# A change to a kernel

A Trainium2 kernel in raw Bass. Each change is traced through the code before it is run; then its result is given, and at the end why.

## The inputs

From the reference program:

~~~python
kernel_name = 'mk_xattn_ffn_d1_seqx_r8_6cf414'
~~~

The reference program's inputs, by name, type and shape:

~~~text
x: float32 [2, 512, 128]
ctx_1024: float32 [2, 77, 128]
L0_xattn_Wq: float32 [128, 128]
L0_xattn_bq: float32 [128]
L0_xattn_Wk: float32 [128, 128]
L0_xattn_bk: float32 [128]
L0_xattn_Wv: float32 [128, 128]
L0_xattn_bv: float32 [128]
L0_ffn_gate_w: float32 [128, 8]
L0_ffn_gate_b: float32 [8]
L0_ffn_w1: float32 [8, 128, 512]
L0_ffn_b1: float32 [8, 512]
L0_ffn_w2: float32 [8, 512, 128]
L0_ffn_b2: float32 [8, 128]
~~~

## The kernel

This version passes the check below. Parts that the changes do not touch are left out, as marked.

~~~python
from contextlib import ExitStack
import concourse.bass as bass
from concourse import mybir
F32 = mybir.dt.float32
BF16 = mybir.dt.bfloat16
F16 = mybir.dt.float16
U32 = mybir.dt.uint32
I32 = mybir.dt.int32
ALU = mybir.AluOpType
ACT = mybir.ActivationFunctionType
AX_X = mybir.AxisListType.X
P = 128
EPS = 1e-5
LOG_TINY = -87.33654
BIG = 4096.0
def xattn_moe_kernel(nc, x, ctx_in, Wq, bq, Wk, bk, Wv, bv, gate_w, gate_b, w1, b1, w2, b2, out):
    B, SQ, D = x.shape
    SKV = ctx_in.shape[1]
    E, _, H = w1.shape
    N = B * SQ
    I = SQ // P
    T = B * I
    S = E - 1
    J = S + T
    C = H // P
    SCALE = 1.0 / float(D) ** 0.5
    EXT = D + E
    ROW = EXT + 2
    RING = 8
    LOG_I, LOG_T, LOG_SQ = (n.bit_length() - 1 for n in (I, T, SQ))
    assert D == P and H == C * P and SKV <= P and B == 2 and E == 8 and T == S + 1
    assert (I, T, SQ) == (1 << LOG_I, 1 << LOG_T, 1 << LOG_SQ)
    rows_dram = nc.dram_tensor("token_rows", [N, ROW], F32).ap()
    with ExitStack() as ctx:
        def sb(name, shape, dt=F32):
            return ctx.enter_context(nc.sbuf_tensor(name, shape, dt))
        def sem(name):
            return ctx.enter_context(nc.semaphore(name))
        bank = [ctx.enter_context(nc.psum_tensor(f"bank{i}", [P, 512], F32)) for i in range(8)]
        x_sb = sb("x_sb", [P, B, I, EXT])
        ctx_sb = sb("ctx_sb", [SKV, B, D])
        wq_sb, wk_sb, wv_sb = sb("wq_sb", [P, D]), sb("wk_sb", [P, D]), sb("wv_sb", [P, D])
# ... lines 43 to 46 left out
        w2_sb = sb("w2_sb", [P, S, C, D])
        b1_sb, b1T = sb("b1_sb", [E * C, P]), sb("b1T", [P, E, C])
        w1_more, w2_more = sb("w1_more", [P, T, H]), sb("w2_more", [P, T, C, D])
        b1_more, b2_more = sb("b1_more", [P, T, C]), sb("b2_more", [P, T, D])
        ident = sb("ident", [P, P])
        centre = sb("centre", [P, P])
        before = sb("before", [P, P], BF16)
# ... lines 54 to 68 left out
        bq_share = sb("bq_share", [P, 1])
        vT, v_sb = sb("vT", [P, B, SKV]), sb("v_sb", [SKV, B, EXT])
        stats, mv, varp, rstd = sb("stats", [P, T, 6]), sb("mv", [P, T, 2]), sb("varp", [P, T]), sb("rstd", [P, T])
        std = sb("std", [P, T])
        shift, mean_n = sb("shift", [P, T]), sb("mean_n", [P, T])
        xn, xT = sb("xn", [P, B, I, D]), sb("xT", [P, B, I, P])
        p_sb, pn_sb = sb("p_sb", [P, B, I, SKV]), sb("pn_sb", [P, B, I, SKV])
        smax, nsmax, ssum, sinv = (sb(n, [P, B, I]) for n in ("smax", "nsmax", "ssum", "sinv"))
        pT = sb("pT", [SKV, B, I, P])
        rows = sb("rows", [P, B, I, ROW])
        stats2, mv2, varp2, rstd2 = (sb("stats2", [P, T, 6]), sb("mv2", [P, T, 2]), sb("varp2", [P, T]),
# ... lines 80 to 110 left out
        ctx_loaded, wq_loaded, wk_loaded, wv_loaded = (sem(n) for n in (
            "ctx_loaded", "wq_loaded", "wk_loaded", "wv_loaded"))
        bk_loaded, gate_loaded, experts_loaded, b1_loaded = (sem(n) for n in (
            "bk_loaded", "gate_loaded", "experts_loaded", "b1_loaded"))
        bq_share_ready = sem("bq_share_ready")
        bq_loaded, gw_loaded, bv_col_loaded = sem("bq_loaded"), sem("gw_loaded"), sem("bv_col_loaded")
        b2_loaded = sem("b2_loaded")
        pool_chain, dve_chain = sem("pool_chain"), sem("dve_chain")
        ident_ready, consts_ready, centre_ready, ones_bf_ready, ones_row_ready, warm_ready = (sem(n) for n in (
            "ident_ready", "consts_ready", "centre_ready", "ones_bf_ready", "ones_row_ready", "warm_ready"))
        ctxT_ps, wqT_ps, kT_ps, sw_ps, vT_ps, v_ps, gwc_ps = (sem(n) for n in (
            "ctxT_ps", "wqT_ps", "kT_ps", "sw_ps", "vT_ps", "v_ps", "gwc_ps"))
        ctxT_ready, wqT_ready, kT_ready, gwc_ready, score_w_ready, vT_ready, v_ready = (sem(n) for n in (
            "ctxT_ready", "wqT_ready", "kT_ready", "gwc_ready", "score_w_ready", "vT_ready", "v_ready"))
        var_ready, rstd_ready, shift_ready = sem("var_ready"), sem("rstd_ready"), sem("shift_ready")
        act_xn_ready, dve_xn_ready, xT_ps, xT_ready = sem("act_xn_ready"), sem("dve_xn_ready"), sem("xT_ps"), sem("xT_ready")
        s_ps, max_ready, p_ready, pT_ps, pT_ready = (sem(n) for n in (
            "s_ps", "max_ready", "p_ready", "pT_ps", "pT_ready"))
        pn_ready, x1_ps, stats_ready = sem("pn_ready"), sem("x1_ps"), sem("stats_ready")
        xg_ready, x1_ready, zd_ready, ez_ready = (sem(n) for n in ("xg_ready", "x1_ready", "zd_ready", "ez_ready"))
        pick_ready, weight_ready, esum_ready = sem("pick_ready"), sem("weight_ready"), sem("esum_ready")
        lo_f_ready, away_ready, act_hot_ready = sem("lo_f_ready"), sem("away_ready"), sem("act_hot_ready")
        lo_ready, pool_hot_ready, means_ready = sem("lo_ready"), sem("pool_hot_ready"), sem("means_ready")
        chosen_ready, rank_ps, hot_ready, slot_ps = (sem(n) for n in (
            "chosen_ready", "rank_ps", "hot_ready", "slot_ps"))
        rows_ready, rows_stored = sem("rows_ready"), sem("rows_stored")
        src_ready, dst_ready, table_ready = sem("src_ready"), sem("dst_ready"), sem("table_ready")
        gathered = [sem(f"gathered{k}") for k in range(RING)]
        more_loaded = [sem(f"more_loaded{k}") for k in range(T)]
        late_stored = [sem(f"late_stored{j}") for j in range(T, J)]
        xs_ready, xsT_ps, xsT_ready, y_ps, y_ready, y_stored = (sem(n) for n in (
            "xs_ready", "xsT_ps", "xsT_ready", "y_ps", "y_ready", "y_stored"))
        xb2_ready = sem("xb2_ready")
        act_h_ps, act_h_ready, dve_h_ps, dve_h_ready = (sem(n) for n in (
            "act_h_ps", "act_h_ready", "dve_h_ps", "dve_h_ready"))
        x_dram = x.rearrange("b (p i) d -> b p i d", i=I)
        rows_store = rows_dram.rearrange("(p t) c -> p t c", t=T)
        out_dram = out.rearrange("b s d -> (b s) d")
        s_bank, pT_bank, xT_bank = [bank[0], bank[1]], [bank[2], bank[3]], [bank[6], bank[7]]
        def s_tile(b, i, n=SKV + E):
            return s_bank[b][:, i * (SKV + E):i * (SKV + E) + n]
        def x1_tile(b, i):
            return bank[4 + 2 * b + i // 2][:, (i % 2) * EXT:(i % 2 + 1) * EXT]
        def w1_of(j, c):
            return (w1_sb[:, j] if j < S else w1_more[:, j - S])[:, c * P:(c + 1) * P]
        def w2_of(j, c):
            return w2_sb[:, j, c, :] if j < S else w2_more[:, j - S, c, :]
        def b1_of(j, c):
            return b1T[:, j + 1, c:c + 1] if j < S else b1_more[:, j - S, c:c + 1]
        def b2_of(j):
            return b2_wide[:, j, :] if j < S else b2_more[:, j - S, :]
        xsT_bank = [bank[6], bank[0]]
        act_h_bank, dve_h_bank = [bank[4], bank[2]], [bank[5], bank[3]]
        y_bank = [bank[7], bank[1]]
        HALF = C // 2
        ACT_XN = 1
        POOL_HOT, ACT_HOT = 3, 2
        WARM = [28, 9, 0, 24, 0, 0, 0, 80, 44, 30, 2]
        def is_a_tile(eng, tiles, j):
            return eng.If(tiles > j)
        block = ctx.enter_context(nc.Block())
        @block.sync
        def _(sp):
            sp.dma_start(x_sb[:, 0, :, 0:D], x_dram[0]).then_inc(x_loaded[0], 16)
            sp.dma_start(x_sb[:, 1, :, 0:D], x_dram[1]).then_inc(x_loaded[1], 16)
            sp.dma_start(bk_sb[:, :], bk.rearrange("(d a) -> d a", a=1)).then_inc(bk_loaded, 16)
            sp.dma_start(bq_sb[:, :], bq.rearrange("(d a) -> d a", a=1)).then_inc(bq_loaded, 16)
            sp.dma_start(gw_sb[:, :], gate_w).then_inc(gw_loaded, 16)
            sp.dma_start(bv_col[:, :], bv.rearrange("(d a) -> d a", a=1)).then_inc(bv_col_loaded, 16)
            sp.dma_start(bv_sb[:, :], bv.rearrange("(a d) -> a d", a=1)).then_inc(wv_loaded, 16)
            sp.dma_start(gb_sb[:, :], gate_b.rearrange("(a e) -> a e", a=1).to_broadcast([P, E])).then_inc(gate_loaded, 16)
            sp.dma_start(b1_sb[:, :], b1.rearrange("e (c q) -> (e c) q", q=P)).then_inc(b1_loaded, 16)
            for lo_e, hi_e in ((1, E // 2), (E // 2, E)):
                sp.dma_start(w1_sb[:, lo_e - 1:hi_e - 1], w1[lo_e:hi_e].rearrange("e d h -> d e h")).then_inc(experts_loaded, 16)
                for e in range(lo_e, hi_e):
                    sp.dma_start(w2_sb[:, e - 1], w2[e].rearrange("(c p) d -> p c d", p=P)).then_inc(experts_loaded, 16)
            sp.dma_start(b2_wide[:, :, :], b2[1:].rearrange("e d -> (e d)").rearrange("(a f) -> a f", a=1)
                         .to_broadcast([P, S * D])).then_inc(b2_loaded, 16)
            for b in range(B):
                sp.wait_ge(x1_ready, 2 * (b + 1))
                sp.dma_start(rows_store[:, b * I:(b + 1) * I, 0:EXT], rows[:, b, :, 0:EXT]).then_inc(rows_stored, 16)
            sp.wait_ge(means_ready, B)
            sp.wait_ge(rows_ready, 1)
            sp.dma_start(rows_store[:, :, EXT:], rows[:, :, :, EXT:].rearrange("p b i c -> p (b i) c")).then_inc(rows_stored, 16)
            sp.wait_ge(table_ready, 1)
            tiles = sp.value_load(table[0:1, T:T + 1], min_val=T, max_val=J)
            def fetch_weights(k):
                e = sp.value_load(table[0:1, k:k + 1], min_val=0, max_val=E - 1)
                here = more_loaded[k]
                sp.dma_start(w1_more[:, k, :], w1[bass.ds(e, 1)].rearrange("e d h -> d (e h)")).then_inc(here, 16)
                sp.dma_start(w2_more[:, k], w2[bass.ds(e, 1)].rearrange("e (c p) d -> p (e c) d", p=P)).then_inc(here, 16)
                sp.dma_start(b1_more[:, k, :], b1T[:, bass.ds(e, 1), :].rearrange("p e c -> p (e c)")).then_inc(here, 16)
                sp.dma_start(b2_more[:, k, :], b2[bass.ds(e, 1)].to_broadcast([P, D])).then_inc(here, 16)
            sp.wait_ge(gathered[1], 16)
# ... lines 205 to 215 left out
        def _(pool):
            made = [0]
            def step(ins):
                made[0] += 1
                ins.then_inc(pool_chain, 1)
            step(pool.memset(ident[:, :], 0.0))
            pool.memset(ones_bf[:, :], 1.0).then_inc(ones_bf_ready, 1)
            pool.wait_ge(pool_chain, 1)
            pool.affine_select(out=ident[:, :], in_=ident[:, :], compare_op=ALU.not_equal, fill=1.0, base=0,
                               pattern=[[-1, P]], channel_multiplier=1).then_inc(ident_ready, 1)
            step(pool.memset(centre[:, :], -1.0 / D))
# ... lines 227 to 235 left out
            def inverse_root(src, dst, b, at):
                pool.wait_ge(var_ready, at)
                t = slice(b * I, (b + 1) * I)
                pool.tensor_tensor(dst[:, t], src[:, t], half[:, :], ALU.pow).then_inc(rstd_ready, 1)
# ... lines 240 to 258 left out
            pool.wait_ge(esum_ready, 1)
            pool.tensor_tensor(rows[:, :, :, EXT + 1], weighted[:, :].rearrange("p (b i) -> p b i", b=B),
                               inv_esum[:, :].rearrange("p (b i) -> p b i", b=B), ALU.mult).then_inc(rows_ready, 1)
            pool.wait_ge(lo_ready, 1)
            for t in range(T - POOL_HOT, T):
                ins = pool.tensor_scalar(lo_hot[:, t, :], lo_iota[:, :], lo[:, t:t + 1], None, ALU.is_equal)
            ins.then_inc(pool_hot_ready, 1)
            def gather(j):
                pool.indirect_dma_start(gat[:, j, :], None, rows_dram,
                                        bass.IndirectOffsetOnAxis(src_row[:, j:j + 1], 0)).then_inc(gathered[j % RING], 16)
            def scatter(j):
                pool.wait_ge(y_ready, j + 1)
                pool.indirect_dma_start(out_dram, bass.IndirectOffsetOnAxis(dst_row[:, j:j + 1], 0), y_sb[:, j, :], None,
                                        bounds_check=N - 1, oob_is_err=False).then_inc(
                                            y_stored if j < T else late_stored[j - T], 16)
# ... lines 274 to 276 left out
                gather(j)
            pool.wait_ge(table_ready, 1)
            tiles = pool.value_load(table[0:1, T:T + 1], min_val=T, max_val=J)
            pool.wait_ge(dst_ready, 1)
            def gather_ahead(j):
                pool.wait_ge(gathered[j % RING], 16 * (j // RING))
                gather(j)
            for j in range(J):
                ahead = j + RING
                if ahead < T:
                    gather_ahead(ahead)
                elif ahead < J:
                    with pool.If(tiles > ahead):
                        gather_ahead(ahead)
                if j < T:
                    scatter(j)
                else:
                    with pool.If(tiles > j):
                        scatter(j)
        @block.scalar
        def _(act):
            act.wait_ge(warm_ready, 1)
            act.activation(warm[:, :], warm[:, :], ACT.Exp)
            act.dma_start(ctx_sb[:, :, :], ctx_in.rearrange("b s d -> s b d")).then_inc(ctx_loaded, 16)
            act.dma_start(wk_sb[:, :], Wk).then_inc(wk_loaded, 16)
            act.dma_start(wq_sb[:, :], Wq).then_inc(wq_loaded, 16)
            act.dma_start(wv_sb[:, :], Wv).then_inc(wv_loaded, 16)
            act.wait_ge(ctxT_ps, 1)
            act.copy(ctxT[:, :, :], bank[0][:, 0:B * SKV].rearrange("p (b s) -> p b s", b=B)).then_inc(ctxT_ready, 1)
            act.wait_ge(bq_loaded, 16)
            act.mul(bq_share[:, :], bq_sb[:, :], 1.0 / D).then_inc(bq_share_ready, 1)
            act.wait_ge(kT_ps, 1)
            act.wait_ge(bk_loaded, 16)
            act.activation(kT[:, :, :], bank[2][:, 0:B * SKV].rearrange("p (b s) -> p b s", b=B), ACT.Identity,
                           bias=bk_sb[:, 0:1]).then_inc(kT_ready, 1)
            act.wait_ge(bq_share_ready, 1)
            act.wait_ge(wqT_ps, 1)
            act.activation(wqT[:, :], bank[1][:, 0:P], ACT.Identity, bias=bq_share[:, 0:1]).then_inc(wqT_ready, 1)
            def normalize(b):
                act.wait_ge(x_loaded[b], 16)
                act.wait_ge(shift_ready, b + 1)
                for i in range(ACT_XN):
                    t = b * I + i
                    act.activation(xn[:, b, i], x_sb[:, b, i, 0:D], ACT.Identity, bias=shift[:, t:t + 1],
                                   scale=rstd[:, t:t + 1]).then_inc(act_xn_ready, 1)
            normalize(0)
            act.wait_ge(sw_ps, 1)
            act.copy(score_w[:, :, 0:SKV], bank[3][:, 0:B * SKV].rearrange("p (b s) -> p b s", b=B)).then_inc(
                score_w_ready, 1)
            act.wait_ge(xT_ps, 1)
            act.copy(xT[:, 0], xT_bank[0][:, :].rearrange("p (i q) -> p i q", i=I)).then_inc(xT_ready, 1)
            normalize(1)
            act.wait_ge(vT_ps, 1)
            act.wait_ge(bv_col_loaded, 16)
            act.activation(vT[:, :, :], bank[2][:, 0:B * SKV].rearrange("p (b s) -> p b s", b=B), ACT.Identity,
                           bias=bv_col[:, 0:1]).then_inc(vT_ready, 1)
            act.wait_ge(xT_ps, 2)
            act.copy(xT[:, 1], xT_bank[1][:, :].rearrange("p (i q) -> p i q", i=I)).then_inc(xT_ready, 1)
            def exp_scores(b):
                act.wait_ge(max_ready, b + 1)
                for i in range(I):
                    act.activation(p_sb[:, b, i], s_tile(b, i, SKV), ACT.Exp, bias=nsmax[:, b, i:i + 1], scale=SCALE,
                                   accum_out=ssum[:, b, i:i + 1]).then_inc(p_ready, 1)
            exp_scores(0)
            exp_scores(1)
            act.wait_ge(pT_ps, 1)
            act.copy(pT[:, 0], pT_bank[0][0:SKV, :].rearrange("p (i q) -> p i q", i=I)).then_inc(pT_ready, 1)
            act.wait_ge(pT_ps, 2)
            act.copy(pT[:, 1], pT_bank[1][0:SKV, :].rearrange("p (i q) -> p i q", i=I)).then_inc(pT_ready, 1)
            for k in range(2 * B):
                act.wait_ge(stats_ready, k + 1)
                act.copy(rows[:, k // 2, k % 2 * 2:k % 2 * 2 + 2, 0:EXT],
                         bank[4 + k][:, 0:2 * EXT].rearrange("p (i d) -> p i d", i=2)).then_inc(x1_ready, 1)
            act.wait_ge(zd_ready, 1)
            act.activation(ez[:, :, :], zd[:, :, :], ACT.Exp).then_inc(ez_ready, 1)
            act.wait_ge(consts_ready, 1)
            act.wait_ge(lo_f_ready, 1)
            mine = range(T - POOL_HOT - ACT_HOT, T - POOL_HOT)
            for t in mine:
                act.activation(away[:, t, :], lo_iota[:, :], ACT.Abs, bias=lo_f[:, t:t + 1], scale=-1.0).then_inc(away_ready, 1)
            for k, t in enumerate(mine):
                act.wait_ge(away_ready, k + 1)
                act.activation(lo_hot[:, t, :], away[:, t, :], ACT.Relu, bias=1.0, scale=-1.0).then_inc(act_hot_ready, 1)
            def copy_xsT(j):
                act.wait_ge(xsT_ps, j + 1)
                act.copy(xsT[:, j % 2], xsT_bank[j % 2][:, 0:P]).then_inc(xsT_ready, 1)
            def relu_half(j):
                if j >= S:
                    act.wait_ge(more_loaded[j - S], 64)
                act.wait_ge(act_h_ps, j + 1)
                for c in range(HALF):
                    act.activation(hT[:, j % 2, c], act_h_bank[j % 2][:, c * P:(c + 1) * P], ACT.Relu,
                                   bias=b1_of(j, c)).then_inc(act_h_ready, 1)
            act.wait_ge(table_ready, 1)
            tiles = act.value_load(table[0:1, T:T + 1], min_val=T, max_val=J)
            def step_and_next(j):
                if j + 1 < T:
                    copy_xsT(j + 1)
                    relu_half(j)
                elif j + 1 < J:
                    with act.If(tiles > j + 1):
                        copy_xsT(j + 1)
                        relu_half(j)
                        step_and_next(j + 1)
                    with act.Else():
                        relu_half(j)
                else:
                    relu_half(j)
# ... lines 385 to 388 left out
        def _(dve):
            made = [0]
            def step(ins):
                made[0] += 1
                ins.then_inc(dve_chain, 1)
                return made[0]
            def settled(at=None):
                dve.wait_ge(dve_chain, made[0] if at is None else at)
            def over_e(a, n=E):
                return a.unsqueeze(2).to_broadcast([a.shape[0], a.shape[1], n])
            def over_t(a, n=T):
                return a.unsqueeze(1).to_broadcast([a.shape[0], n, a.shape[1]])
            def variance(src, b, stats, mv, varp):
                for i in range(I):
                    last = step(dve.bn_stats(stats[:, b * I + i, :], src(i)))
                for i in range(I):
                    settled(last - I + 1 + i)
                    step(dve.bn_aggr(mv[:, b * I + i, :], stats[:, b * I + i, :]))
                settled()
                t = slice(b * I, (b + 1) * I)
                dve.tensor_scalar(varp[:, t], mv[:, t, 1], EPS, None, ALU.add).then_inc(var_ready, 1)
            def row_shift(b):
                ts = slice(b * I, (b + 1) * I)
                dve.wait_ge(rstd_ready, b + 1)
                step(dve.tensor_tensor(mean_n[:, ts], mv[:, ts, 0], rstd[:, ts], ALU.mult))
                settled()
                dve.tensor_scalar(shift[:, ts], mean_n[:, ts], -1.0, 1.0, ALU.mult, ALU.add).then_inc(shift_ready, 1)
            def normalize(t):
                dve.tensor_scalar(xn[:, t // I, t % I], x_sb[:, t // I, t % I, 0:D], rstd[:, t:t + 1], shift[:, t:t + 1],
                                  ALU.mult, ALU.add).then_inc(dve_xn_ready, 1)
            dve.memset(warm[:, :], 0.0).then_inc(warm_ready, 1)
            for b in range(B):
                dve.wait_ge(x_loaded[b], 16)
                variance(lambda i: x_sb[:, b, i, 0:D], b, stats, mv, varp)
            row_shift(0)
            dve.wait_ge(shift_ready, 1)
            for t in range(ACT_XN, I):
                normalize(t)
            dve.wait_ge(gwc_ps, 1)
            dve.tensor_copy(score_w[:, :, SKV:], over_t(bank[4][:, 0:E], B)).then_inc(gwc_ready, 1)
            row_shift(1)
            std_at = step(dve.tensor_tensor(std[:, :], varp[:, :], rstd[:, :], ALU.mult))
            dve.wait_ge(shift_ready, 2)
            for t in range(I + ACT_XN, T):
                normalize(t)
            def row_max(b):
                dve.wait_ge(s_ps, b + 1)
                step(dve.tensor_reduce(smax[:, b], s_bank[b][:, 0:I * (SKV + E)].rearrange(
                    "p (i s) -> p i s", i=I)[:, :, 0:SKV], AX_X, ALU.max))
                settled(std_at)
                dve.tensor_tensor(x_sb[:, b, :, D:], s_bank[b][:, 0:I * (SKV + E)].rearrange(
                    "p (i s) -> p i s", i=I)[:, :, SKV:], over_e(std[:, b * I:(b + 1) * I]), ALU.mult).then_inc(xg_ready, 1)
                settled()
                dve.tensor_scalar(nsmax[:, b], smax[:, b], -SCALE, None, ALU.mult).then_inc(max_ready, 1)
            def softmax(b):
                dve.wait_ge(p_ready, I * (b + 1))
                step(dve.reciprocal(sinv[:, b], ssum[:, b]))
                settled()
                dve.tensor_tensor(pn_sb[:, b], p_sb[:, b], over_e(sinv[:, b], SKV), ALU.mult).then_inc(pn_ready, 1)
            row_max(0)
            dve.wait_ge(v_ps, 1)
            dve.tensor_copy(v_sb[:, :, :], bank[5][0:SKV, 0:B * EXT].rearrange("p (b d) -> p b d", b=B))
            dve.tensor_copy(b1T[:, :, :], bank[5][:, B * EXT:B * EXT + E * C].rearrange("p (e c) -> p e c", c=C)).then_inc(v_ready, 1)
            row_max(1)
            softmax(0)
            softmax(1)
            for b in range(B):
                for i in range(I):
                    if i % 2 == 0:
                        dve.wait_ge(x1_ps, 2 * b + i // 2 + 1)
                    ins = dve.bn_stats(stats2[:, b * I + i, :], x1_tile(b, i)[:, 0:D])
                    if i % 2 == 1:
                        ins.then_inc(stats_ready, 1)
                for i in range(I):
                    t = b * I + i
                    if i % 2 == 0:
                        dve.wait_ge(stats_ready, 2 * b + i // 2 + 1)
                    step(dve.bn_aggr(mv2[:, t, :], stats2[:, t, :]))
                settled()
                ts = slice(b * I, (b + 1) * I)
                dve.tensor_scalar(varp2[:, ts], mv2[:, ts, 1], EPS, None, ALU.add).then_inc(var_ready, 1)
                dve.tensor_copy(rows[:, b, :, EXT], mv2[:, ts, 0]).then_inc(means_ready, 1)
            dve.wait_ge(gate_loaded, 16)
            dve.wait_ge(consts_ready, 1)
            for b in range(B):
                dve.wait_ge(x1_ready, 2 * (b + 1))
                dve.wait_ge(rstd_ready, B + b + 1)
                ts = slice(b * I, (b + 1) * I)
                step(dve.tensor_tensor(zr[:, ts, :], rows[:, b, :, D:EXT], over_e(rstd2[:, ts], E), ALU.mult))
                settled()
                step(dve.tensor_tensor(z[:, ts, :], zr[:, ts, :], over_t(gb_sb[:, :], I), ALU.add))
                settled()
                for i in range(I):
                    step(dve.max(top[:, b * I + i, :], z[:, b * I + i, :]))
                settled()
                if b == B - 1:
                    step(dve.tensor_tensor(gap[:, :], top[:, :, 1], top[:, :, 0], ALU.subtract))
                for i in range(I):
                    t = b * I + i
                    index_at = step(dve.max_index(top_at[:, t, :], top[:, t, :], z[:, t, :]))
            dve.tensor_tensor(zd[:, :, :], top[:, :, :], over_e(top[:, :, 0], 8), ALU.subtract).then_inc(zd_ready, 1)
            settled(index_at)
            step(dve.scalar_tensor_tensor(out=second[:, :], in0=gap[:, :], scalar=LOG_TINY, in1=top_at[:, :, 1],
                                          op0=ALU.is_gt, op1=ALU.mult))
# ... lines 493 to 535 left out
                step(dve.tensor_scalar(lo_hot[:, t, :], lo_iota[:, :], lo[:, t:t + 1], None, ALU.is_equal))
            settled(moved_at)
            tile_at = step(dve.tensor_tensor(tile_of[:, :], from_own[:, :], moved[:, :], ALU.add))
            settled(tile_at)
            step(dve.tensor_tensor(hit[:, :, 1, :], over_e(tile_of[:, :], J), over_t(j_iota[:, :]), ALU.is_equal))
            settled()
            dve.tensor_tensor(hit[:, :, 0, :], hit[:, :, 1, :], over_e(token[:, :], J), ALU.mult).then_inc(hot_ready, 1)
            cmpj_at = step(dve.tensor_tensor(cmpj[:, :, :], over_t(first[0:1, 1:]), j_less_e[:, :, :], ALU.is_le))
            dve.wait_ge(slot_ps, 1)
            dve.tensor_copy(src_row[:, :], bank[3][:, 0:J]).then_inc(src_ready, 1)
            row_at = step(dve.tensor_copy(row_int[:, :], bank[3][:, 0:J]))
            step(dve.tensor_scalar(emptyv[:, :], bank[3][:, J:2 * J], -BIG, BIG, ALU.mult, ALU.add))
            settled(cmpj_at)
            step(dve.tensor_reduce(expert_f[:, :], cmpj[:, :, :], AX_X, ALU.add))
            step(dve.tensor_scalar(table[:, T:T + 1], first[0:1, E:E + 1], float(E), None, ALU.add))
            settled(made[0] - 1)
            dve.tensor_scalar(table[:, 0:T], expert_f[:, :], float(E - 1), None, ALU.min).then_inc(table_ready, 1)
            settled(row_at)
            step(dve.tensor_scalar(part_p[:, :], row_int[:, :], LOG_T, LOG_I, ALU.arith_shift_right, ALU.arith_shift_left))
            step(dve.tensor_scalar(part_b[:, :], row_int[:, :], I, LOG_SQ - LOG_I, ALU.bitwise_and, ALU.arith_shift_left))
            step(dve.tensor_single_scalar(part_i[:, :], row_int[:, :], I - 1, ALU.bitwise_and))
            settled(made[0] - 1)
            step(dve.tensor_tensor(part_pb[:, :], part_p[:, :], part_b[:, :], ALU.add))
            settled(made[0] - 1)
            step(dve.tensor_tensor(part_ie[:, :], part_i[:, :], emptyv[:, :], ALU.add))
            settled()
            dve.tensor_tensor(dst_row[:, :], part_pb[:, :], part_ie[:, :], ALU.add).then_inc(dst_ready, 1)
            def scale_rows(j):
                dve.wait_ge(gathered[j % RING], 16 * (j // RING + 1))
                dve.tensor_scalar(xs[:, j % 2], gat[:, j, 0:D], gat[:, j, EXT:EXT + 1], gat[:, j, EXT + 1:EXT + 2], ALU.subtract,
                                  ALU.mult).then_inc(xs_ready, 1)
            def relu_half(j):
                if j >= S:
                    dve.wait_ge(more_loaded[j - S], 64)
                dve.wait_ge(dve_h_ps, j + 1)
                for c in range(HALF, C):
                    dve.tensor_scalar(hT[:, j % 2, c], dve_h_bank[j % 2][:, (c - HALF) * P:(c - HALF + 1) * P],
                                      b1_of(j, c), 0.0, ALU.add, ALU.max).then_inc(dve_h_ready, 1)
                if j >= 2:
                    dve.wait_ge(y_ready, j - 1)
                dve.tensor_tensor(xb2[:, j % 2], gat[:, j, 0:D], b2_of(j), ALU.add).then_inc(xb2_ready, 1)
            def add_residual(j):
                dve.wait_ge(xb2_ready, j + 1)
                dve.wait_ge(y_ps, j + 1)
                dve.tensor_tensor(y_sb[:, j, :], y_bank[j % 2][:, 0:D], xb2[:, j % 2], ALU.add).then_inc(y_ready, 1)
            def step_and_next(j):
                if j + 1 < T:
                    scale_rows(j + 1)
                    if j >= 2:
                        add_residual(j - 2)
                    relu_half(j)
                elif j + 1 < J:
                    with dve.If(tiles > j + 1):
                        scale_rows(j + 1)
                        add_residual(j - 2)
                        relu_half(j)
                        step_and_next(j + 1)
                    with dve.Else():
                        finish(j)
                else:
                    finish(j)
            def finish(j):
                add_residual(j - 2)
                relu_half(j)
                add_residual(j - 1)
                add_residual(j)
            dve.wait_ge(b2_loaded, 16)
            dve.wait_ge(table_ready, 1)
            tiles = dve.value_load(table[0:1, T:T + 1], min_val=T, max_val=J)
            scale_rows(0)
            for j in range(T):
                step_and_next(j)
        @block.tensor
        def _(pe):
            def keep_warm(n, to):
                for _ in range(n):
                    pe.matmul(to[:, 0:P], ones_bf[:, :], ones_bf[:, :], start=True, stop=True)
            pe.wait_ge(ones_bf_ready, 1)
            keep_warm(WARM[0], bank[7])
            pe.wait_ge(ident_ready, 1)
            pe.wait_ge(ctx_loaded, 16)
            for b in range(B):
                ins = pe.transpose(bank[0][:, b * SKV:(b + 1) * SKV], ctx_sb[:, b, :], ident[0:SKV, 0:SKV])
            ins.then_inc(ctxT_ps, 1)
            keep_warm(WARM[1], bank[7])
            pe.wait_ge(wk_loaded, 16)
            pe.wait_ge(ctxT_ready, 1)
            ctxT_all = ctxT[:, :, :].rearrange("p b s -> p (b s)")
            pe.matmul(bank[2][:, 0:B * SKV], wk_sb[:, :], ctxT_all, start=True, stop=True).then_inc(kT_ps, 1)
            pe.wait_ge(centre_ready, 1)
            pe.wait_ge(wq_loaded, 16)
            pe.matmul(bank[1][:, 0:P], wq_sb[:, :], centre[:, :], start=True, stop=True).then_inc(wqT_ps, 1)
            pe.wait_ge(gw_loaded, 16)
            pe.matmul(bank[4][:, 0:E], centre[:, :], gw_sb[:, :], start=True, stop=True).then_inc(gwc_ps, 1)
            def transpose_x(b):
                for i in range(I):
                    if i < ACT_XN:
                        pe.wait_ge(act_xn_ready, b * ACT_XN + i + 1)
                    else:
                        pe.wait_ge(dve_xn_ready, b * (I - ACT_XN) + i - ACT_XN + 1)
                    ins = pe.transpose(xT_bank[b][:, i * P:(i + 1) * P], xn[:, b, i], ident[:, :])
                ins.then_inc(xT_ps, 1)
            keep_warm(WARM[10], bank[7])
            pe.wait_ge(kT_ready, 1)
            pe.wait_ge(wqT_ready, 1)
            pe.matmul(bank[3][:, 0:B * SKV], wqT[:, :], kT[:, :, :].rearrange("p b s -> p (b s)"),
                      start=True, stop=True).then_inc(sw_ps, 1)
            transpose_x(0)
            def scores(b):
                pe.wait_ge(xT_ready, b + 1)
                for i in range(I):
                    ins = pe.matmul(s_tile(b, i), xT[:, b, i], score_w[:, b], start=True, stop=True)
                ins.then_inc(s_ps, 1)
            pe.wait_ge(wv_loaded, 32)
            pe.matmul(bank[2][:, 0:B * SKV], wv_sb[:, :], ctxT_all, start=True, stop=True).then_inc(vT_ps, 1)
            v_bank = bank[5]
            def values(b):
                o = v_bank[0:SKV, b * EXT:b * EXT + D]
                pe.matmul(o, ctxT[:, b, :], wv_sb[:, :], start=True, stop=False)
                pe.matmul(o, ones_row[:, 0:SKV], bv_sb[:, :], start=False, stop=True)
            pe.wait_ge(ones_row_ready, 1)
            values(0)
            pe.wait_ge(gwc_ready, 1)
            pe.wait_ge(score_w_ready, 1)
            scores(0)
            transpose_x(1)
            values(1)
            pe.wait_ge(vT_ready, 1)
            for b in range(B):
                pe.matmul(v_bank[0:SKV, b * EXT + D:(b + 1) * EXT], vT[:, b, :], score_w[:, b, SKV:],
                          start=True, stop=True)
            pe.wait_ge(b1_loaded, 16)
            pe.transpose(v_bank[:, B * EXT:B * EXT + E * C], b1_sb[:, :], ident[0:E * C, 0:E * C]).then_inc(v_ps, 1)
            scores(1)
            def transpose_p(b):
                pe.wait_ge(pn_ready, b + 1)
                for i in range(I):
                    ins = pe.transpose(pT_bank[b][0:SKV, i * P:(i + 1) * P], pn_sb[:, b, i], ident[:, :])
                ins.then_inc(pT_ps, 1)
            def add_x(b):
                pe.wait_ge(xg_ready, b + 1)
                for i in range(I):
                    pe.matmul(x1_tile(b, i), ident[:, :], x_sb[:, b, i, :], start=i % 2 == 0, stop=False,
                              skip_group_check=True)
            def attend(b):
                pe.wait_ge(pT_ready, b + 1)
                for i in range(I):
                    ins = pe.matmul(x1_tile(b, i), pT[:, b, i], v_sb[:, b], start=False, stop=True, skip_group_check=True)
                    if i % 2 == 1:
                        ins.then_inc(x1_ps, 1)
            pe.wait_ge(v_ready, 1)
            add_x(0)
            keep_warm(WARM[4], bank[2])
            transpose_p(0)
            add_x(1)
            keep_warm(WARM[5], bank[0])
            transpose_p(1)
            attend(0)
            attend(1)
            keep_warm(WARM[7], bank[2])
            pe.wait_ge(consts_ready, 1)
            pe.wait_ge(chosen_ready, 1)
            rank = bank[2][:, 0:(T + 1) * E]
            pe.matmul(rank, ones_bf[0:1, :], skip0[:, :, :].rearrange("a t e -> a (t e)"), start=True, stop=False,
                      skip_group_check=True)
            for t in range(T):
                pe.matmul(rank[:, (t + 1) * E:], ones_bf[:, :],
                          chosen[:, t, :].unsqueeze(1).to_broadcast([P, T - t, E]),
                          start=False, stop=False, skip_group_check=True)
            pe.matmul(rank, before[:, :], chosen[:, :, :].rearrange("p t e -> p (t e)"), start=False, stop=True,
                      skip_group_check=True).then_inc(rank_ps, 1)
            keep_warm(WARM[8], bank[0])
            pe.wait_ge(hot_ready, 1)
            pe.wait_ge(pool_hot_ready, 1)
            pe.wait_ge(act_hot_ready, ACT_HOT)
            for t in range(T):
                ins = pe.matmul(bank[3][:, 0:2 * J], lo_hot[:, t, :], hit[:, t].rearrange("p a j -> p (a j)"),
                                start=t == 0, stop=t == T - 1)
            ins.then_inc(slot_ps, 1)
            def turn_x(j):
                pe.wait_ge(xs_ready, j + 1)
                pe.transpose(xsT_bank[j % 2][:, 0:P], xs[:, j % 2], ident[:, :]).then_inc(xsT_ps, 1)
            def layer1(j):
                if j >= S:
                    pe.wait_ge(more_loaded[j - S], 64)
                pe.wait_ge(xsT_ready, j + 1)
                for c in range(C):
                    to, at, done = ((act_h_bank, c, act_h_ps) if c < HALF else (dve_h_bank, c - HALF, dve_h_ps))
                    ins = pe.matmul(to[j % 2][:, at * P:(at + 1) * P], w1_of(j, c), xsT[:, j % 2], start=True, stop=True)
                    if c in (HALF - 1, C - 1):
                        ins.then_inc(done, 1)
                    if j == 0 and c == HALF - 1:
                        turn_x(1)
            def layer2(j):
                if j >= 2:
                    pe.wait_ge(y_ready, j - 1)
                for c in range(C):
                    if c < HALF:
                        pe.wait_ge(act_h_ready, HALF * j + c + 1)
                    else:
                        pe.wait_ge(dve_h_ready, (C - HALF) * j + c - HALF + 1)
                    ins = pe.matmul(y_bank[j % 2][:, 0:D], hT[:, j % 2, c], w2_of(j, c), start=c == 0, stop=c == C - 1)
                ins.then_inc(y_ps, 1)
            def step_and_next(j):
                if j + 1 < T:
                    layer1(j)
                    if j:
                        turn_x(j + 1)
                        layer2(j - 1)
                elif j + 1 < J:
                    with pe.If(tiles > j + 1):
                        layer1(j)
                        turn_x(j + 1)
                        layer2(j - 1)
                        step_and_next(j + 1)
                    with pe.Else():
                        layer1(j)
                        layer2(j - 1)
                        layer2(j)
                else:
                    layer1(j)
                    layer2(j - 1)
                    layer2(j)
# ... lines 759 to 766 left out
_INS = ['x', 'ctx_1024', 'L0_xattn_Wq', 'L0_xattn_bq', 'L0_xattn_Wk', 'L0_xattn_bk', 'L0_xattn_Wv', 'L0_xattn_bv',
        'L0_ffn_gate_w', 'L0_ffn_gate_b', 'L0_ffn_w1', 'L0_ffn_b1', 'L0_ffn_w2', 'L0_ffn_b2']
def kernel(**inputs):
# ... lines 770 to 775 left out
    for name in _INS:
        a = _np.ascontiguousarray(inputs[name])
        arrays[f"in_{name}"] = a
        args.append(nc.dram_tensor(f"in_{name}", a.shape, _mybir.dt.from_np(a.dtype), kind="ExternalInput").ap())
    shape = inputs['x'].shape
    args.append(nc.dram_tensor("out_0", shape, _mybir.dt.float32, kind="ExternalOutput").ap())
# ... lines 782 to 785 left out
~~~

## The check

Each version is built for the chip and then run in the instruction-level simulator with its race detector on. The run must end, and the outputs must be finite and agree with the reference within bounds. A version can fail by a data race, a semaphore race, a deadlock, NaN or inf, wrong values, a read of memory that it has not written, or a refusal by the build. The simulator fills memory that was never written with NaN and refuses most reads of bytes that still belong to an earlier tile.

## Change 1, to the kernel above

~~~diff
--- before.py
+++ after.py
@@ -146,7 +146,8 @@
         x_dram = x.rearrange("b (p i) d -> b p i d", i=I)
         rows_store = rows_dram.rearrange("(p t) c -> p t c", t=T)
         out_dram = out.rearrange("b s d -> (b s) d")
-        s_bank, pT_bank, xT_bank = [bank[0], bank[1]], [bank[2], bank[3]], [bank[6], bank[7]]
+        s_bank = [bank[0], bank[1]]
+        pT_bank, xT_bank = [[bank[2], bank[0]], [bank[3], bank[1]]], [[bank[6], bank[7]], [bank[4], bank[5]]]
         def s_tile(b, i, n=SKV + E):
             return s_bank[b][:, i * (SKV + E):i * (SKV + E) + n]
         def x1_tile(b, i):
@@ -312,6 +313,11 @@
             act.wait_ge(bq_share_ready, 1)
             act.wait_ge(wqT_ps, 1)
             act.activation(wqT[:, :], bank[1][:, 0:P], ACT.Identity, bias=bq_share[:, 0:1]).then_inc(wqT_ready, 1)
+            def evict_pairs(b, to, banks, rows_n, done, ready):
+                for h in range(I // 2):
+                    act.wait_ge(done, 2 * b + h + 1)
+                    act.copy(to[:, b, 2 * h:2 * h + 2], banks[b][h][0:rows_n, 0:2 * P]
+                             .rearrange("p (i q) -> p i q", i=2)).then_inc(ready, 1)
             def normalize(b):
                 act.wait_ge(x_loaded[b], 16)
                 act.wait_ge(shift_ready, b + 1)
@@ -323,15 +329,13 @@
             act.wait_ge(sw_ps, 1)
             act.copy(score_w[:, :, 0:SKV], bank[3][:, 0:B * SKV].rearrange("p (b s) -> p b s", b=B)).then_inc(
                 score_w_ready, 1)
-            act.wait_ge(xT_ps, 1)
-            act.copy(xT[:, 0], xT_bank[0][:, :].rearrange("p (i q) -> p i q", i=I)).then_inc(xT_ready, 1)
+            evict_pairs(0, xT, xT_bank, P, xT_ps, xT_ready)
             normalize(1)
             act.wait_ge(vT_ps, 1)
             act.wait_ge(bv_col_loaded, 16)
             act.activation(vT[:, :, :], bank[2][:, 0:B * SKV].rearrange("p (b s) -> p b s", b=B), ACT.Identity,
                            bias=bv_col[:, 0:1]).then_inc(vT_ready, 1)
-            act.wait_ge(xT_ps, 2)
-            act.copy(xT[:, 1], xT_bank[1][:, :].rearrange("p (i q) -> p i q", i=I)).then_inc(xT_ready, 1)
+            evict_pairs(1, xT, xT_bank, P, xT_ps, xT_ready)
             def exp_scores(b):
                 act.wait_ge(max_ready, b + 1)
                 for i in range(I):
@@ -339,10 +343,8 @@
                                    accum_out=ssum[:, b, i:i + 1]).then_inc(p_ready, 1)
             exp_scores(0)
             exp_scores(1)
-            act.wait_ge(pT_ps, 1)
-            act.copy(pT[:, 0], pT_bank[0][0:SKV, :].rearrange("p (i q) -> p i q", i=I)).then_inc(pT_ready, 1)
-            act.wait_ge(pT_ps, 2)
-            act.copy(pT[:, 1], pT_bank[1][0:SKV, :].rearrange("p (i q) -> p i q", i=I)).then_inc(pT_ready, 1)
+            evict_pairs(0, pT, pT_bank, SKV, pT_ps, pT_ready)
+            evict_pairs(1, pT, pT_bank, SKV, pT_ps, pT_ready)
             for k in range(2 * B):
                 act.wait_ge(stats_ready, k + 1)
                 act.copy(rows[:, k // 2, k % 2 * 2:k % 2 * 2 + 2, 0:EXT],
@@ -446,11 +448,11 @@
                 settled()
                 dve.tensor_tensor(pn_sb[:, b], p_sb[:, b], over_e(sinv[:, b], SKV), ALU.mult).then_inc(pn_ready, 1)
             row_max(0)
-            dve.wait_ge(v_ps, 1)
-            dve.tensor_copy(v_sb[:, :, :], bank[5][0:SKV, 0:B * EXT].rearrange("p (b d) -> p b d", b=B))
-            dve.tensor_copy(b1T[:, :, :], bank[5][:, B * EXT:B * EXT + E * C].rearrange("p (e c) -> p e c", c=C)).then_inc(v_ready, 1)
             row_max(1)
             softmax(0)
+            dve.wait_ge(v_ps, 1)
+            dve.tensor_copy(v_sb[:, :, :], bank[3][0:SKV, 0:B * EXT].rearrange("p (b d) -> p b d", b=B))
+            dve.tensor_copy(b1T[:, :, :], bank[3][:, B * EXT:B * EXT + E * C].rearrange("p (e c) -> p e c", c=C)).then_inc(v_ready, 1)
             softmax(1)
             for b in range(B):
                 for i in range(I):
@@ -571,6 +573,7 @@
                 for c in range(HALF, C):
                     dve.tensor_scalar(hT[:, j % 2, c], dve_h_bank[j % 2][:, (c - HALF) * P:(c - HALF + 1) * P],
                                       b1_of(j, c), 0.0, ALU.add, ALU.max).then_inc(dve_h_ready, 1)
+            def add_b2(j):
                 if j >= 2:
                     dve.wait_ge(y_ready, j - 1)
                 dve.tensor_tensor(xb2[:, j % 2], gat[:, j, 0:D], b2_of(j), ALU.add).then_inc(xb2_ready, 1)
@@ -581,12 +584,15 @@
             def step_and_next(j):
                 if j + 1 < T:
                     scale_rows(j + 1)
+                    if j:
+                        add_b2(j - 1)
                     if j >= 2:
                         add_residual(j - 2)
                     relu_half(j)
                 elif j + 1 < J:
                     with dve.If(tiles > j + 1):
                         scale_rows(j + 1)
+                        add_b2(j - 1)
                         add_residual(j - 2)
                         relu_half(j)
                         step_and_next(j + 1)
@@ -595,8 +601,10 @@
                 else:
                     finish(j)
             def finish(j):
+                add_b2(j - 1)
                 add_residual(j - 2)
                 relu_half(j)
+                add_b2(j)
                 add_residual(j - 1)
                 add_residual(j)
             dve.wait_ge(b2_loaded, 16)
@@ -633,8 +641,9 @@
                         pe.wait_ge(act_xn_ready, b * ACT_XN + i + 1)
                     else:
                         pe.wait_ge(dve_xn_ready, b * (I - ACT_XN) + i - ACT_XN + 1)
-                    ins = pe.transpose(xT_bank[b][:, i * P:(i + 1) * P], xn[:, b, i], ident[:, :])
-                ins.then_inc(xT_ps, 1)
+                    ins = pe.transpose(xT_bank[b][i // 2][:, i % 2 * P:(i % 2 + 1) * P], xn[:, b, i], ident[:, :])
+                    if i % 2 == 1:
+                        ins.then_inc(xT_ps, 1)
             keep_warm(WARM[10], bank[7])
             pe.wait_ge(kT_ready, 1)
             pe.wait_ge(wqT_ready, 1)
@@ -642,53 +651,56 @@
                       start=True, stop=True).then_inc(sw_ps, 1)
             transpose_x(0)
             def scores(b):
-                pe.wait_ge(xT_ready, b + 1)
-                for i in range(I):
+                for i in range(I):
+                    if i % 2 == 0:
+                        pe.wait_ge(xT_ready, 2 * b + i // 2 + 1)
                     ins = pe.matmul(s_tile(b, i), xT[:, b, i], score_w[:, b], start=True, stop=True)
                 ins.then_inc(s_ps, 1)
             pe.wait_ge(wv_loaded, 32)
             pe.matmul(bank[2][:, 0:B * SKV], wv_sb[:, :], ctxT_all, start=True, stop=True).then_inc(vT_ps, 1)
-            v_bank = bank[5]
+            v_bank = bank[3]
             def values(b):
                 o = v_bank[0:SKV, b * EXT:b * EXT + D]
                 pe.matmul(o, ctxT[:, b, :], wv_sb[:, :], start=True, stop=False)
                 pe.matmul(o, ones_row[:, 0:SKV], bv_sb[:, :], start=False, stop=True)
             pe.wait_ge(ones_row_ready, 1)
-            values(0)
             pe.wait_ge(gwc_ready, 1)
             pe.wait_ge(score_w_ready, 1)
+            values(0)
             scores(0)
             transpose_x(1)
             values(1)
+            scores(1)
             pe.wait_ge(vT_ready, 1)
             for b in range(B):
                 pe.matmul(v_bank[0:SKV, b * EXT + D:(b + 1) * EXT], vT[:, b, :], score_w[:, b, SKV:],
                           start=True, stop=True)
             pe.wait_ge(b1_loaded, 16)
             pe.transpose(v_bank[:, B * EXT:B * EXT + E * C], b1_sb[:, :], ident[0:E * C, 0:E * C]).then_inc(v_ps, 1)
-            scores(1)
             def transpose_p(b):
                 pe.wait_ge(pn_ready, b + 1)
                 for i in range(I):
-                    ins = pe.transpose(pT_bank[b][0:SKV, i * P:(i + 1) * P], pn_sb[:, b, i], ident[:, :])
-                ins.then_inc(pT_ps, 1)
+                    ins = pe.transpose(pT_bank[b][i // 2][0:SKV, i % 2 * P:(i % 2 + 1) * P], pn_sb[:, b, i], ident[:, :])
+                    if i % 2 == 1:
+                        ins.then_inc(pT_ps, 1)
             def add_x(b):
                 pe.wait_ge(xg_ready, b + 1)
                 for i in range(I):
                     pe.matmul(x1_tile(b, i), ident[:, :], x_sb[:, b, i, :], start=i % 2 == 0, stop=False,
                               skip_group_check=True)
             def attend(b):
-                pe.wait_ge(pT_ready, b + 1)
-                for i in range(I):
+                for i in range(I):
+                    if i % 2 == 0:
+                        pe.wait_ge(pT_ready, 2 * b + i // 2 + 1)
                     ins = pe.matmul(x1_tile(b, i), pT[:, b, i], v_sb[:, b], start=False, stop=True, skip_group_check=True)
                     if i % 2 == 1:
                         ins.then_inc(x1_ps, 1)
-            pe.wait_ge(v_ready, 1)
             add_x(0)
             keep_warm(WARM[4], bank[2])
             transpose_p(0)
             add_x(1)
             keep_warm(WARM[5], bank[0])
+            pe.wait_ge(v_ready, 1)
             transpose_p(1)
             attend(0)
             attend(1)
~~~

### Trace

1. Diff in order.
 - Bank table: `pT_bank` becomes banks 2/0 for b=0 and 3/1 for b=1. `xT_bank` becomes 6/7 for b=0 and 4/5 for b=1.
 - ACT: `evict_pairs` copies two tiles per increment. It replaces the four whole copies of xT and pT.
 - DVE: the v_sb and b1T copies move from after `row_max(0)` to after `softmax(0)`, and read bank 3.
 - DVE: the b2 addition leaves `relu_half` and becomes `add_b2`, called one step later and in `finish` (xb2, xb2_ready, y_ready).
 - PE: `transpose_x` and `transpose_p` increment per pair. `scores` and `attend` wait per pair.
 - PE: v_bank is bank 3, `values(0)` moves after two waits, `scores(1)` moves ahead of the vT products, and `v_ready` is waited for later.

2. Sizes. B=2, E=8, S=7, T=8, I=4, J=15, EXT=136. Each pair tile takes 2·128 fp32 = 1 KiB of a bank. v_bank uses 272 + 8·C columns at the same offsets as in bank 5, so it still fits. In `evict_pairs` the destination `to[:, b, 2 * h:2 * h + 2]` is [rows, 2, 128] and the source is 256 columns viewed the same way, with `rows_n` P for xT and SKV for pT. ACT may read PSUM. Shapes agree.

3. Semaphore counts for xT. PE increments `xT_ps` at i=1 and 3: 1, 2 for b=0, and 3, 4 for b=1. ACT waits `2 * b + h + 1`: 1, 2, 3, 4. `scores` waits at i=0 and i=2 on the same values of `xT_ready`, and matmul i reads xT[:, b, i] of the pair just waited for. The pT counts are identical in `transpose_p`, `evict_pairs` and `attend`. Each semaphore has one incrementing engine.

4. Banks 6 and 7 for xT, b=0. Earlier writers are PE warm matmuls on bank 7, on the same queue; the Trainium skill states that matmuls complete in program order. ACT reads bank 6 while PE may write bank 7, which are different banks. The next writer is `add_x(1)`, after `scores(0)` has waited `xT_ready` 2. Ordered.

5. Is bank 4 still being read when `transpose_x(1)` writes it? DVE reads bank 4 for `gwc_ready`, and PE executes `pe.wait_ge(gwc_ready, 1)` before `values(0)`, hence before `transpose_x(1)`. Bank 5 has no earlier reader now. `add_x(0)` overwrites both after `scores(1)`, which has waited `xT_ready` 4. Thus dropping `v_ready` before `add_x(0)` exposes neither bank.

6. Bank 3 holds the score weights first; ACT copies them out with `score_w_ready`. `values(0)` now stands after `pe.wait_ge(score_w_ready, 1)`, so that read is finished. Its start=True and accumulating matmul are adjacent on PE, as are those of `values(1)`. The later start=True products clear only bits, and no open sum remains there, so the v data stay. Transpose of b1 comes last and raises `v_ps`.
 DVE reads bank 3 after `v_ps`. `transpose_p(1)` overwrites its first half, and `pe.wait_ge(v_ready, 1)` is directly before it. The two DVE copies run in strict FIFO on that engine, with the increment on the later one. `attend(0)` reads v_sb after that same wait.

7. Banks 0 and 1 receive pT while they held scores. For b=0 the readers are DVE's max and xg, and ACT's four Exp instructions. PE waits `xg_ready` 1 in `add_x(0)`. `transpose_p(0)` waits `pn_ready` 1, and DVE issues that product after `p_ready` 4 and the settled reciprocal, so all four Exp reads of bank 0 are complete; the max precedes them through `max_ready`. For b=1, `xg_ready` 2, `p_ready` 8 and `pn_ready` 2 do the same for bank 1.
 Bank 2 held vT; `vT_ready` was waited for before the v products. WARM[4] and WARM[5] are both 0, so no warm matmul lands in bank 2 or 0 during these evictions.

8. Later users of the pT banks. `attend(1)` ends after `pT_ready` 4, so ACT has evacuated banks 2, 0, 3 and 1 before WARM[7]=80 on bank 2, the rank in bank 2, WARM[8]=44 on bank 0, slots in bank 3, and y in bank 1. The x1 groups in banks 4–7 see no start=True between `add_x` and `attend`: transposes in between go to banks 2, 0, 3, 1. Their accumulate bits survive.

9. Can the reordering lock? DVE now needs `s_ps` 2 in `row_max(1)` before v. PE reaches `scores(1)` after `transpose_x(1)` and `values(1)`. That transpose needs ACT's `normalize(1)`, which follows evictions 1 and 2, and DVE's normalizations, which precede `row_max(0)`. ACT's `evict_pairs(1)` follows vT, whose `vT_ps` PE raised before `values(0)`. Then `softmax(0)` needs ACT's `exp_scores(0)`, which needs `max_ready` 1 only. `v_ps` on PE needs vT and b1 loads, not DVE's softmax. PE's later `v_ready` wait follows `add_x(1)`, fed by `row_max(1)`. No cycle.

10. `add_b2` by hand. j=0: xs(1), relu 0. j=1: `add_b2(0)`, relu 1. j=2: `add_b2(1)`, then `add_residual(0)` waits `xb2_ready` 1, with two increments issued. j=3: `add_b2(2)` rewrites xb2[0] after waiting `y_ready` 1, that is residual 0, done at j=2. j=6: `add_b2(5)` waits `y_ready` 4, residual 3 from j=5. At j=7 with tiles=8, `finish(7)` does `add_b2(6)` (`y_ready` 5), residual 5, relu 7, `add_b2(7)` (`y_ready` 6, just issued), residuals 6 and 7 (`xb2_ready` 7 and 8). With more tiles, j=7 does `add_b2(6)` inside the If and the nested call continues; the last trip j=14 goes to `finish(14)`, so every tile gets exactly one addition.

11. Does `add_b2(j)` read b2_more before its load? For j ≥ 7 the call follows `relu_half(j)`, which keeps `dve.wait_ge(more_loaded[j - S], 64)`, either in the previous step or in `finish`. gat[:, j] was waited for in `scale_rows(j)`, and gat has its own column per j.

12. Did removing the `y_ready` wait from `relu_half` open hT or xs? hT[j % 2] was read by layer2(j-2); `add_residual(j-2)` still waits `y_ps` j-1 before `relu_half(j)`. xs[(j+1) % 2] was read by turn_x(j-1); the preceding `relu_half(j-1)` waited `dve_h_ps` j, which PE raises only in layer1(j-1), after `xsT_ready` j. PE's layer2 waits for `y_ready` j-1 before reuse of its y bank, and DVE issues those residuals without needing that layer2. No cycle.

13. Some kernel lines are left out, among them 759 to 766 with the main PE calls; the verdict rests on printed lines. The riskiest new access is `transpose_p(1)` writing bank 3 and bank 1 over v and scores. `pe.wait_ge(v_ready, 1)` closes the first and `pn_ready` 2, behind `p_ready` 8, closes the second. No fault was found, so the forecast is that it passes.

Verdict before the run: it passes the check (chance of passing: 92 in 100).

### Result

The version passed the check.

## Why change 1 passed

A near version failed with a data race:

~~~text
PsumBankConflict: PSUM bank conflict (core 0): Activation READ(bank6) and the earlier PE WRITE(bank6) both use PSUM bank 6, partitions 0-31, and nothing orders them: the earlier instruction is PE instruction #49 and engine Activation is only synchronized with PE instructions through #47.
Prior Instruction I-1400 :  PE Matmult wait:S[dve_xn_ready]>=3 out=[dt.float32@bank6_set+384:[[512, 128], [1, 128]]] in=[dt.float32@ident_set:[[128, 128], [1, 128]], dt.float32@xn_set+384:[[1024, 128], [1, 128]]] start_tensor_calc=True stop_tensor_calc=True is_transpose=True tile_size=(128, 128) tile_position=(0, 0)  update:S[xT_ps]++1
[cut]
~~~

From that version to this one:

~~~diff
--- before.py
+++ after.py
@@ -147,5 +147,6 @@
         rows_store = rows_dram.rearrange("(p t) c -> p t c", t=T)
         out_dram = out.rearrange("b s d -> (b s) d")
-        s_bank, pT_bank, xT_bank = [bank[0], bank[1]], [bank[2], bank[3]], [bank[6], bank[7]]
+        s_bank = [bank[0], bank[1]]
+        pT_bank, xT_bank = [[bank[2], bank[0]], [bank[3], bank[1]]], [[bank[6], bank[7]], [bank[4], bank[5]]]
         def s_tile(b, i, n=SKV + E):
             return s_bank[b][:, i * (SKV + E):i * (SKV + E) + n]
@@ -316,5 +317,5 @@
                 for h in range(I // 2):
                     act.wait_ge(done, 2 * b + h + 1)
-                    act.copy(to[:, b, 2 * h:2 * h + 2], banks[b][0:rows_n, 2 * h * P:(2 * h + 2) * P]
+                    act.copy(to[:, b, 2 * h:2 * h + 2], banks[b][h][0:rows_n, 0:2 * P]
                              .rearrange("p (i q) -> p i q", i=2)).then_inc(ready, 1)
             def normalize(b):
@@ -641,5 +642,5 @@
                     else:
                         pe.wait_ge(dve_xn_ready, b * (I - ACT_XN) + i - ACT_XN + 1)
-                    ins = pe.transpose(xT_bank[b][:, i * P:(i + 1) * P], xn[:, b, i], ident[:, :])
+                    ins = pe.transpose(xT_bank[b][i // 2][:, i % 2 * P:(i % 2 + 1) * P], xn[:, b, i], ident[:, :])
                     if i % 2 == 1:
                         ins.then_inc(xT_ps, 1)
@@ -680,5 +681,5 @@
                 pe.wait_ge(pn_ready, b + 1)
                 for i in range(I):
-                    ins = pe.transpose(pT_bank[b][0:SKV, i * P:(i + 1) * P], pn_sb[:, b, i], ident[:, :])
+                    ins = pe.transpose(pT_bank[b][i // 2][0:SKV, i % 2 * P:(i % 2 + 1) * P], pn_sb[:, b, i], ident[:, :])
                     if i % 2 == 1:
                         ins.then_inc(pT_ps, 1)
~~~

The riskiest spot is the pairwise eviction. ACT copies tiles 0 and 1 after `act.wait_ge(done, 2 * b + h + 1)` is met at 1, while PE goes straight on to transposes 2 and 3; nothing orders those two against the copy. What keeps this legal is the bank table `[[bank[6], bank[7]], [bank[4], bank[5]]]` together with `xT_bank[b][i // 2]` and `banks[b][h]`: the pair being read and the pair being written lie in different banks.

The near version kept both pairs in one bank. Its message names a PE write at `bank6_set+384` that raises `xT_ps` after `dve_xn_ready>=3`, which is tile 3 of b=0. ACT was synchronized with PE only through #47, the unprinted instruction that is likely tile 1's transpose; #49 is tile 3. The reading ACT instruction is not printed; it is likely the h=0 copy of columns 0 to 255. The columns are disjoint, yet the bank and partitions 0-31 are shared. The rule comes from the message and agrees with the Trainium skill's PSUM page: guard by bank and 32-partition quadrant, not by address.

The pT pairs follow the same pattern with banks 2/0 and 3/1; a conflict there in the near version was not run. Reuse of banks 0 and 1 is closed by `pn_ready`, and of bank 3 by `v_ready`.

On a chip. No chip run of this version is shown, and a pass in the simulator leaves that open.

The trace in hindsight. The forecast was right. Step 4 decided it: ACT reads bank 6 while PE may write bank 7. Step 3 supplies the counts that let the two overlap, and steps 6 and 7 close the reuse of banks 3, 0, 1 and 2. Step 13 ranks `transpose_p(1)` as the riskiest access, whereas the near version's failure lay in the xT pair of step 4. The `finish` and last-tile sequences of steps 10 to 12 use printed helpers; the left-out PE calls were noted, not traced. The pass leaves steps 9 and 10 unrefuted in the simulated run; it does not say which tile counts that run took.

To carry over. When a whole-bank PSUM eviction is split so that one engine copies the first tiles while PE still produces the next, check that the two parts lie in different banks; disjoint columns of one bank and quadrant still conflict.
